# A change to a kernel

A Trainium2 kernel in raw Bass. Each change is traced through the code before it is run; then its result is given, and at the end why.

## The inputs

From the reference program:

~~~python
kernel_name = 'mk_adaln_ffn_d4_seqx_r4_2518c5'
~~~

The reference program's inputs, by name, type and shape:

~~~text
x: float32 [4, 512, 512]
fside_BxSxS_0: float32 [4, 512, 512]
cond_512: float32 [4, 128]
L0_cond_w: float32 [512]
L0_cond_u: float32 [512]
L0_ffn_w1: float32 [2048, 512]
L0_ffn_b1: float32 [2048]
L0_ffn_ln_g: float32 [2048]
L0_ffn_ln_b: float32 [2048]
L0_ffn_w2: float32 [512, 2048]
L0_ffn_b2: float32 [512]
L1_cond_w: float32 [512]
L1_cond_u: float32 [512]
L1_ffn_w_up: float32 [1024, 512]
L1_ffn_w_down: float32 [512, 1024]
L2_cond_w: float32 [512]
L2_cond_u: float32 [512]
L2_ffn_W_gate: float32 [8, 512]
L2_ffn_w_gate_proj: float32 [8, 512, 256]
L2_ffn_w_up_proj: float32 [8, 512, 256]
L2_ffn_w_down_proj: float32 [8, 256, 512]
L3_cond_w: float32 [512]
L3_cond_u: float32 [512]
L3_ffn_SU_ug: float32 [512]
L3_ffn_SU_dp: float32 [2048]
L3_ffn_Wscale_ug: float32 [4096]
L3_ffn_Wscale_dp: float32 [512]
L3_ffn_W_up: float32 [2048, 512]
L3_ffn_W_gate: float32 [2048, 512]
L3_ffn_W_down: float32 [512, 2048]
~~~

## The kernel

This version passes the check below. Parts that the changes do not touch are left out, as marked.

~~~python
from contextlib import ExitStack
import concourse.bass as bass
from concourse import mybir
F32 = mybir.dt.float32
F32R = mybir.dt.float32r
BF16 = mybir.dt.bfloat16
F16 = mybir.dt.float16
U32 = mybir.dt.uint32
ALU = mybir.AluOpType
ACT = mybir.ActivationFunctionType
AXIS = mybir.AxisListType
ds = bass.ds
P = 128
LAYERS = 4
BATCH, TIME, CH = 4, 512, 512
TOK = BATCH * TIME
CT = CH // P
# ... lines 18 to 23 stand in the diff
NCHUNK = 8
HT = CHUNK // P
GU = CT * CHUNK
DN = HT * CH
WCOLS = 2 * GU + DN
# ... lines 29 to 32 left out
ROUTE_CONSTANTS = (("before", P), ("number", P), ("index", EXPERTS), ("lane", 1), ("token", TILES), ("of_expert", EXPERTS), ("block_of_expert", 1))
ROUTE_COLS = sum(width for _, width in ROUTE_CONSTANTS)
# ... lines 35 to 46 left out
    def at(self, i):
        return self.sem, self.start + (i + 1) * self.step
# ... lines 49 to 51 left out
class Core:
# ... lines 53 to 69 left out
    def sb(self, scope, name, shape, dtype):
        return scope.enter_context(self.nc.sbuf_tensor(name, shape, dtype))
    def pair(self, scope, name, shape, dtype):
        return [self.sb(scope, f"{name}{s}", shape, dtype) for s in range(2)]
    def banks(self, scope, name, shape, dtype=F32):
        return scope.enter_context(self.nc.psum_tensor(name, shape, dtype))
# ... lines 76 to 79 left out
class Tables:
    def __init__(self, core, scope, c, d, bank):
        self.c, self.d, self.bank, self.events = c, d, bank, core.event
        sb = lambda n, k: core.sb(scope, n, [P, k], F32)
# ... lines 84 to 86 left out
        self.loaded, self.constants, self.tf_sum = core.event("tab_loaded", 16), core.event("tab_constants"), core.event("tab_cond_sum")
# ... lines 88 to 93 left out
    def cond_sum(self, eng):
        eng.wait_ge(*self.loaded.at(4))
        eng.wait_ge(*self.constants.at(0))
        eng.matmul(self.bank[:, 0:BATCH], self.c["ones"][:, :], self.cond[:, :], start=True, stop=True).then_inc(*self.tf_sum.inc)
    def functions(self, eng):
        eng.wait_ge(*self.constants.at(0))
# ... lines 100 to 105 left out
    def set_constants(self, eng):
# ... lines 107 to 114 left out
        eng.memset(c["ones"][:, :], 1.0).then_inc(*self.constants.inc)
# ... lines 116 to 118 left out
        eng.tensor_copy(c["H128"][:, :], self.h128[:, :])
# ... lines 120 to 144 left out
class WholeTransform:
# ... lines 146 to 154 left out
    def product(self, eng, i, p):
        eng.wait_ge(*self.loaded[p].at(i // 2))
        if i >= 1:
            eng.wait_ge(*self.out_done.at(i - 1))
        eng.matmul(self.bank[:, :], self.h[:, :], self.a[p][:, :], start=True, stop=True).then_inc(*self.multiplied.inc)
    def evacuate(self, eng, i, p):
# ... lines 161 to 163 left out
        eng.activation(self.out[p][:, :], self.bank[:, :], ACT.Copy).then_inc(*self.out_done.inc)
# ... lines 165 to 187 left out
class Wkv:
    def __init__(self, core, scope, c, d, out, layer, slots, gate=None, preloads=(), banks=(),
                 first=0, count=UNITS, tiles=None, added=()):
        self.preloads, self.layer, self.c, self.banks = preloads, layer, c, banks
        self.core, self.slots, self.gate, self.count = core, slots, gate, count
# ... lines 193 to 206 left out
    def E(self, name):
        return self.e.setdefault(name, self.core.event(self.tag + name))
# ... lines 209 to 321 left out
    def den_on_tensor(self, eng, i, p):
# ... lines 323 to 326 left out
        if i >= 1:
            eng.wait_ge(*self.E("num_out" if len(self.banks) == 1 and "num" not in self.added else "den_out").at(i - 1))
        parts = (self.eu, self.fd) if "both" in self.added else (self.eu, self.fd, self.bd)
        for t, part in enumerate(parts):
# ... lines 331 to 340 left out
        for t, part in enumerate((self.k, self.fn, self.bn)):
# ... lines 342 to 383 left out
    def take_den(self, eng, i, p):
        fd = self.fd[p][:, :]
        eng.wait_ge(*self.done("den", i))
        eng.activation(fd, self.banks[0][:, :] if self.banks else fd, ACT.Relu, bias=self.c["minus_tiny"][:, :]).then_inc(*self.E("den_out").inc)
# ... lines 388 to 393 left out
        eng.activation(r0, fd, ACT.Ln, bias=self.c["tiny"][:, :]).then_inc(*self.E("ln").inc)
    def take_num(self, eng, i, p):
        eng.wait_ge(*self.E("num").at(i))
        eng.activation(self.fn[p][:, :], self.banks[-1][:, :], ACT.Copy).then_inc(*self.E("num_out").inc)
# ... lines 398 to 400 left out
        eng.activation(r0, r0, ACT.Exp, scale=-1.0).then_inc(*self.E("recip").inc)
# ... lines 402 to 404 left out
    def newton(self, eng, i, p):
# ... lines 406 to 409 left out
        eng.scalar_tensor_tensor(fd, fd, 2.0, r0, ALU.subtract, ALU.mult).then_inc(*self.E("newton").inc)
    def quotient(self, eng, i, p):
        fn, fd = self.fn[p][:, :], self.fd[p][:, :]
        eng.wait_ge(*self.E("newton").at(i))
        eng.wait_ge(*(self.E("num_out").at(i) if self.banks and "num" not in self.added else self.done("num", i)))
        eng.scalar_tensor_tensor(fn, fn, self.neg_gain[:, ds(i, 1)], fd, ALU.mult, ALU.mult).then_inc(*self.E("ratio").inc)
    def gated(self, eng, i, p):
        fn = self.fn[p][:, :]
        eng.wait_ge(*self.E("ratio").at(i))
        eng.tensor_tensor(fn, self.gate[:, ds(i * TIME, TIME)], fn, ALU.mult).then_inc(*self.E("gated").inc)
    def store(self, eng, i, p):
        eng.wait_ge(*self.E("ratio" if self.gate is None else "gated").at(i))
# ... lines 422 to 427 left out
def front(core, c, d, z_out, down_mid):
# ... lines 429 to 431 left out
    E = lambda n: e.setdefault(n, core.event(f"front_{n}"))
# ... lines 433 to 436 left out
    with ExitStack() as s:
        gate = core.sb(s, "gate", [P, CT * TOK], F32)
# ... lines 439 to 460 left out
        def _(eng):
# ... lines 462 to 488 left out
        def _(eng):
# ... lines 490 to 509 left out
        def _(eng):
            def gates(slabs):
                for k in slabs:
                    eng.wait_ge(*x_in.at(k))
                    eng.activation(gate[:, k * TOK:(k + 1) * TOK], c["x"][:, k, :], ACT.Sigmoid).then_inc(*gate_done.inc)
                eng.preload_act_table_set(EXP_LN_TABLES)
# ... lines 516 to 540 left out
        def _(eng):
# ... lines 542 to 585 left out
def layer0(core, c, d, z_in, wkv_out, tern):
    nc = core.nc
    e = {}
    def E(name):
        return e.setdefault(name, core.event(f"l0_{name}"))
# ... lines 591 to 599 left out
    with ExitStack() as s:
        pair = lambda n, w, dt=F32: core.pair(s, f"l0_{n}_", [P, w], dt)
# ... lines 602 to 607 left out
        diag = [core.sb(s, "l0_diag", [P, P], F32)] * 2
# ... lines 609 to 617 left out
        w = Wkv(core, s, c, d, wkv_out, 1, 2, preloads=("recip",),
                banks=[core.banks(s, f"l0_wkv{k}", [P, TIME]) for k in range(2)])
# ... lines 620 to 624 left out
        def _(eng):
# ... lines 626 to 655 left out
        def _(eng):
# ... lines 657 to 680 left out
            def up(i, p):
# ... lines 682 to 688 left out
            def cols_of_q2(i, p):
                eng.wait_ge(*E("qm2").at(i))
                eng.wait_ge(*E("silu").at(up_to_last(i + 2)))
# ... lines 692 to 728 left out
        def _(eng):
# ... lines 730 to 736 left out
            def q1_cols(i, p):
                eng.wait_ge(*E("cols_of_q1").at(i))
                if i >= 2:
                    eng.wait_ge(*E("up").at(i - 2))
                eng.activation(qt1[p][:, :], p_t[:, :], ACT.Identity, bias=c["neg_of_half"][:, :]).then_inc(*E("qt1").inc)
            def diagonal(i, p):
                eng.wait_ge(*E("rdq1").at(i))
                if i >= 1:
                    eng.wait_ge(*E("up").at(i - 1))
                eng.activation(diag[p][:, :], c["ident"][:, :], ACT.Identity, scale=rdq1[p][:, :]).then_inc(*E("diag").inc)
            def silu(i, p):
                eng.wait_ge(*E("up").at(i))
                eng.wait_ge(*E("dq1").at(i))
                if i >= 2:
                    eng.wait_ge(*E("t").at(i - 2))
                    eng.wait_ge(*E("ss3").at(i - 2))
                eng.activation(a[p][:, :], p_a[:, :], ACT.Silu, scale=dq1[p][:, :]).then_inc(*E("silu").inc)
            def gelu(i, p):
                eng.wait_ge(*E("silu").at(i))
# ... lines 756 to 807 left out
        def _(eng):
# ... lines 809 to 838 left out
            def inverse1(i, p):
                eng.wait_ge(*E("iv1").at(i))
                if i >= 2:
                    eng.wait_ge(*E("diag").at(i - 2))
# ... lines 843 to 862 left out
        def _(eng):
# ... lines 864 to 917 left out
            eng.tensor_copy(ident16[:, :], c["ident"][:, :]).then_inc(*ident16_ready.inc)
# ... lines 919 to 959 left out
def layer1(core, c, d, ratio, wkv_out, down_mid, down_full, load_up):
    nc = core.nc
    e = {}
    def E(name):
        return e.setdefault(name, core.event(f"l1_{name}"))
    OT = FF1 // P
    r_in = core.dma_event("l1_ratio_loaded")
    with ExitStack() as s:
        pair = lambda n, w, dt=F32: core.pair(s, f"l1_{n}_", [P, w], dt)
        col = lambda n: core.pair(s, f"l1_{n}_", [P, 1], F32)
        rt, gate = pair("rt", CH), pair("gate", CH)
# ... lines 971 to 978 left out
        p_u = core.banks(s, "l1_pu", [P, FF1])
        p_g = core.banks(s, "l1_pg", [P, FF1])
# ... lines 981 to 992 left out
        w = Wkv(core, s, c, d, wkv_out, 2, 2, preloads=("recip",), added=("both", "later", "num"),
                banks=[core.banks(s, "l1_wkv", [P, TIME])])
        block = s.enter_context(nc.Block())
        @block.sync
        def _(eng):
# ... lines 998 to 1020 left out
        def _(eng):
# ... lines 1022 to 1036 left out
            def up(i, p):
# ... lines 1038 to 1046 left out
                last.then_inc(*E("up").inc)
# ... lines 1048 to 1103 left out
        def _(eng):
# ... lines 1105 to 1110 left out
            def q1_cols(i, p):
                eng.wait_ge(*E("cols_of_q1").at(i))
                if i >= 2:
                    eng.wait_ge(*E("up").at(i - 2))
                eng.activation(qt1[p][:, :], p_t[:, :], ACT.Identity, bias=c["neg_of_half"][:, :]).then_inc(*E("qt1").inc)
            def relu_h(i, p):
                eng.wait_ge(*E("up").at(i))
                if i >= 2:
                    eng.wait_ge(*E("difference").at(i - 2))
                eng.activation(h[p][:, :], p_u[:, :], ACT.Relu).then_inc(*E("relu").inc)
# ... lines 1121 to 1123 left out
            def split_h(i, p):
# ... lines 1125 to 1129 left out
                eng.activation(hh[p][:, :], sums[p][:, :], ACT.Copy).then_inc(*E("hh").inc)
# ... lines 1131 to 1141 left out
            def gate_row(i, p):
                if i >= 2:
                    eng.wait_ge(*E("rows_of_z").at(i - 2))
                eng.activation(t3(gate[p][:, :]), x_tile(i), ACT.Sigmoid).then_inc(*E("gate").inc)
            def q2_cols(i, p):
# ... lines 1147 to 1149 left out
                eng.activation(qt2[p][:, :], p_u[:, :], ACT.Identity, bias=c["neg_of_half"][:, :]).then_inc(*E("qt2").inc)
# ... lines 1151 to 1180 left out
        def _(eng):
# ... lines 1182 to 1189 left out
        def _(eng):
            def gated(i, p):
                eng.wait_ge(*r_in[p].at(i // 2))
                eng.wait_ge(*E("gate").at(i))
                eng.tensor_tensor(z[p][:, :], gate[p][:, :], rt[p][:, :], ALU.mult).then_inc(*E("z").inc)
# ... lines 1195 to 1201 left out
            def differences(i, p):
# ... lines 1203 to 1206 left out
                eng.tensor_tensor(sums[p][:, FF1 // 2:], first, second, ALU.subtract).then_inc(*E("difference").inc)
# ... lines 1208 to 1239 left out
            def low_h(i, p):
# ... lines 1241 to 1243 left out
                eng.tensor_tensor(hl[p][:, :], sums[p][:, :], hh[p][:, :].bitcast(F32), ALU.subtract).then_inc(*E("hl").inc)
            def max2(i, p):
# ... lines 1246 to 1248 left out
                eng.tensor_reduce(m2[p][:, :], p_g[:, :], AXIS.X, ALU.max, apply_absolute_value=True).then_inc(*E("m2").inc)
# ... lines 1250 to 1255 left out
            eng.tensor_copy(ident16[:, :], c["ident"][:, :]).then_inc(*ident16_ready.inc)
            hadamard_blocks(eng, H_built, H, c["H128"], 1)
            for j in range(TILES + 4):
# ... lines 1259 to 1276 left out
                for i in due(j, 0, TILES):
                    gated(i, i % 2)
# ... lines 1279 to 1296 left out
class LayerStart:
    def __init__(self, core, scope, d, up_front):
        self.d, self.flat = d, up_front[:, :, :].rearrange("p k n -> p (k n)")
        self.raw = self.flat[:, 0:WCOLS]
        rows = [self.flat[:, WCOLS + t * CH:WCOLS + (t + 1) * CH] for t in range(TPB + CT + HT)]
        self.parts, self.g, self.h = rows[0:TPB], rows[TPB:TPB + CT], rows[TPB + CT:]
# ... lines 1303 to 1310 stand in the diff
                          (self.su[:, :, :].rearrange("p b t -> p (b t)"), "su_dp"), (self.su_ug[:, :], "su_ug")):
            eng.dma_start(dst, self.d[name]).then_inc(*self.in_.inc)
    def load_weights(self, eng, i):
        eng.dma_start(self.raw[:, 0:2 * GU], self.d["gated"][ds(i * (P // BATCH), P), :]).then_inc(*self.w_in.inc)
        eng.dma_start(self.raw[:, 2 * GU:].rearrange("p (h n) -> p h n", h=HT),
                      self.d["down3"][ds(i * (CHUNK // BATCH), CHUNK), :]
                      .rearrange("(h p) n -> p h n", p=P)).then_inc(*self.w2_in[i // BATCH % 2].inc)
class LayerInput:
    def __init__(self, core, scope, c, d, ratio, banks, spare, start):
        self.core, self.c, self.d, self.ratio = core, c, d, ratio
        self.zhi = core.sb(scope, "zhi3", [P, CT, TOK], F32R)
        self.zlo = core.sb(scope, "zlo3", [P, CT, TOK], F32R)
        self.g = start.g
# ... lines 1324 to 1330 stand in the diff
        self.gathered = core.queue_event("in3_gathered", 2 * TPB)
    def E(self, name):
        return self.e.setdefault(name, self.core.event(f"in3_{name}"))
    def high(self, i):
        return self.zhi[:, :, i * TIME:(i + 1) * TIME]
    def low(self, i):
        return self.zlo[:, :, i * TIME:(i + 1) * TIME]
    def x(self, n):
        return self.c["x"][:, n % CT, n // CT * TIME:(n // CT + 1) * TIME]
    def load_ratio(self, eng, i):
# ... lines 1341 to 1343 left out
        eng.dma_start(self.high(i).bitcast(F32), ratio[:, :, i * TIME:(i + 1) * TIME]).then_inc(*self.ratio_in[i].inc)
# ... lines 1345 to 1351 left out
    def diagonals(self, eng, i):
        if i >= 1:
            eng.wait_ge(*self.E("cols_of_y").at(CT * (i - 1) + CT - 1))
# ... lines 1355 to 1361 stand in the diff
        for t in range(TPB):
            eng.wait_ge(*self.gathered[i % 2 * TPB + t].at(i // 2 * 2 + 1))
# ... lines 1364 to 1405 stand in the diff
    def z(self, eng, n):
        k, g = n % CT, self.g[n % CT][:, :]
        if k == 0:
            eng.wait_ge(*self.ratio_in[n // CT].at(0))
# ... lines 1410 to 1419 stand in the diff
        self.residual(eng, n + 1)
# ... lines 1421 to 1437 stand in the diff
    def E(name, step=1):
        return e.setdefault(name, core.event(f"moe_{name}", step))
    ZRS, GATES, ROWS, ZTS, ZCS, HS, OUTS = UNITS, 4, 7, 4, 3, 3, 3
    const_in = E("constants", 16)
# ... lines 1442 to 1445 left out
    DOWN_PIECES, DOWN_PIECE = 4, HT * EXPERTS * CH // 4
# ... lines 1447 to 1450 left out
    with ExitStack() as s:
        up_back = core.sb(s, "moe_up_back", [P, CT // 2, EXPERTS * WCOL], F32)
        up = [t[:, k, :] for t in (up_front, up_back) for k in range(CT // 2)]
        down_w = core.sb(s, "moe_down", [P, HT * EXPERTS * CH], F32)
        turn = core.sb(s, "rt_turn", [P, CT, P + EXPERTS], F32)
        consts = core.sb(s, "rt_consts", [P, ROUTE_COLS], F32)
        columns_of, at = {}, 0
        for name, width in ROUTE_CONSTANTS:
            columns_of[name], at = consts[:, at:at + width], at + width
        before, number, index, lane = (columns_of[n] for n in ("before", "number", "index", "lane"))
# ... lines 1461 to 1467 left out
        of_batch_sum, mask = core.sb(s, "rt_of_batch", [P, EXPERTS], F32), [small(f"mask{p}_", 8) for p in range(2)]
        apart = core.sb(s, "rt_apart", [P, TILES], F32)
        chosen, moved = (core.sb(s, f"rt_{n}", [P, 2, TILES, EXPERTS], F32) for n in ("chosen", "moved"))
        so_far = [core.sb(s, f"rt_so_far{b}", [P, EXPERTS], F32) for b in range(BATCH + 1)]
        weight, source = c["moe_weight"], c["moe_source"]
# ... lines 1473 to 1483 left out
        banks = [psum[:, k * 512:(k + 1) * 512] for k in range(8)]
        turned = psum[:, :].rearrange("p (t k n) -> p t k n", t=TPB, k=CT)
# ... lines 1486 to 1514 left out
        def _(eng):
            def load_ratio(n):
                eng.dma_start(zr[n][:, :], ratio[:, ds((n % CT * BATCH + n // CT) * TIME, TIME)]).then_inc(*ratio_in[n].inc)
            def load_up(k):
                eng.dma_start(up[CT // 2 + k], d["moe_up"][:, ds((CT // 2 + k) * EXPERTS * WCOL, EXPERTS * WCOL)]).then_inc(*back_in.inc)
# ... lines 1520 to 1548 left out
            eng.wait_ge(*E("x_plus_z").at(UNITS - 1))
            for j in range(TURNS + 2):
# ... lines 1551 to 1568 left out
                if j == TURNS:
                    eng.wait_ge(*E("gate_up").at(NB - 1))
# ... lines 1571 to 1576 left out
        def _(eng):
# ... lines 1578 to 1632 left out
            def gate_up(j):
                if j == 0:
                    eng.wait_ge(*up_in.at(UP_AHEAD - 1))
                    eng.wait_ge(*back_in.at(CT // 2 - 1))
                eng.wait_ge(*E("zc").at(j))
                if j >= 2:
                    eng.wait_ge(*E("silu").at(j - 2))
                    eng.wait_ge(*E("h").at(j - 2))
                for k in range(CT):
                    last = eng.matmul(p_gu[j % 2][:, :], zc[j % ZCS][:, k * P:(k + 1) * P], up[k][:, ds(columns[j], WCOL)],
                                      start=k == 0, stop=k == CT - 1)
                    if k == 1 and j + 1 < NB:
                        columns[j + 1] = column(j + 1)
                last.then_inc(*E("gate_up").inc)
# ... lines 1647 to 1722 left out
        def _(eng):
            def gate(n):
                if n >= GATES:
                    eng.wait_ge(*E("z").at(n - GATES))
                eng.activation(g[n % GATES][:, :], x_unit(n), ACT.Sigmoid).then_inc(*E("gate").inc)
            def weights():
                eng.wait_ge(*E("apart").at(0))
                for k, sign in ((0, 1.0), (1, -1.0)):
                    eng.activation(weight[:, :, k], apart[:, :], ACT.Sigmoid, scale=sign).then_inc(*E("weight").inc)
            def take_in_slot(b):
                eng.wait_ge(*E("in_slots").at(b))
                eng.activation(in_slot[:, b, :].rearrange("p (a n) -> p a n", a=2), p_slots[b], ACT.Copy).then_inc(*E("in_slot").inc)
            def rows(b):
# ... lines 1736 to 1738 left out
                for t in range(TPB):
# ... lines 1740 to 1744 left out
                    eng.activation(zrow[i % ROWS][:, :].rearrange("p (k n) -> p k n", k=CT), turned[:, t, :, 0:P], ACT.Copy).then_inc(*E("zrow").inc)
            def take_z(j):
                eng.wait_ge(*E("cols_of_z").at(j))
                if j >= ZCS:
                    eng.wait_ge(*E("gate_up").at(j - ZCS))
                eng.activation(zc[j % ZCS][:, :], p_zt[j % 2][:, :], ACT.Copy).then_inc(*E("zc").inc)
            def silu(j):
                eng.wait_ge(*E("gate_up").at(j))
                if j >= HS:
                    eng.wait_ge(*E("cols_of_h").at(j - HS))
                eng.activation(sg[j % HS][:, :], p_gu[j % 2][:, 0:EXP_H], ACT.Silu).then_inc(*E("silu").inc)
            def take_h(j):
# ... lines 1757 to 1759 left out
                eng.activation(hc[j % 2][:, :], p_ht[j % 2][:, 0:EXP_H], ACT.Copy).then_inc(*E("hc").inc)
            def out(j):
# ... lines 1762 to 1764 left out
                eng.activation(eo[j % OUTS][:, :], p_eo[j % 2][:, :], ACT.Copy).then_inc(*E("eo").inc)
# ... lines 1766 to 1833 left out
        def _(eng):
# ... lines 1835 to 1865 left out
        def _(eng):
            def z(n):
                eng.wait_ge(*ratio_in[n % ZRS].at(n // ZRS))
                eng.wait_ge(*E("gate").at(n))
# ... lines 1870 to 1914 left out
            def weights_apart():
                eng.tensor_tensor(apart[:, :], top[:, :, 0], top[:, :, 1], ALU.subtract).then_inc(*E("apart").inc)
            def tables():
                link = lambda ins: links(eng, ins, links.n)
                eng.wait_ge(*E("counts").at(0))
                eng.tensor_tensor(count[:, :], p_count[:, 0:EXPERTS], first_slot[:, :], ALU.subtract).then_inc(*E("counted").inc)
# ... lines 1921 to 1945 left out
            def hidden(j):
                eng.wait_ge(*E("silu").at(j))
                eng.tensor_tensor(sg[j % HS][:, :], p_gu[j % 2][:, EXP_H:], sg[j % HS][:, :], ALU.mult).then_inc(*E("h").inc)
# ... lines 1949 to 1952 left out
            eng.tensor_scalar(so_far[0][:, :], index, float(TOK // P), None, ALU.mult).then_inc(*E("so_far").inc)
            eng.tensor_scalar(first_slot[:, :], index, float(TOK), None, ALU.mult).then_inc(*E("first_slot").inc)
# ... lines 1955 to 1975 left out
            eng.wait_ge(*E("x_plus_z").at(UNITS - 1))
            w.set_ends(eng)
            for j in range(TURNS + 1):
# ... lines 1979 to 2010 left out
                for n in block_of(j, 0, 3):
                    hidden(n)
                for n in block_of(j, 0, 4):
                    hidden(n)
# ... lines 2015 to 2024 left out
    def over(eng, *what):
        for name in what:
# ... lines 2027 to 2031 left out
            elif name == "sources":
                eng.wait_ge(*E("sources").at(0))
                for k in range(2):
                    eng.wait_ge(*E("weight").at(k))
            elif name in ("ratio", "newton"):
                eng.wait_ge(*w.E(name).at(UNITS - 1))
# ... lines 2038 to 2040 left out
def gated_ffn(core, c, d, ratio, block, before, start):
    nc = core.nc
    e = {}
    def E(name, step=1):
        return e.setdefault(name, core.event(f"ffn3_{name}", step))
# ... lines 2046 to 2051 stand in the diff
        hf = start.h
        hh = [core.pair(s, f"ffn3_hh{t}_", [P, TIME], F32R) for t in range(HT)]
        hl = [core.pair(s, f"ffn3_hl{t}_", [P, TIME], F32R) for t in range(HT)]
        ws, su, out_s = start.ws, start.su, start.out_s
        gate_s = core.sb(s, "ffn3_gate_scale", [P, NCHUNK, BATCH], F32)
        up_s = core.sb(s, "ffn3_up_scale", [P, NCHUNK, BATCH], F32)
        gate_c = core.pair(s, "ffn3_gate_chunk", [P, HT], F32)
# ... lines 2059 to 2064 stand in the diff
            return parts[slot // BATCH][:, at:at + P]
        @block.sync
        def _(eng):
            def load(i, slot):
                if slot % BATCH:
                    return
                if i >= BATCH:
                    eng.wait_ge(*w_lo.at(i // BATCH - 1))
                start.load_weights(eng, i)
            def send_out(i, slot):
                if i >= N - BATCH:
                    eng.wait_ge(*E("x").at(i))
                    b = i - (N - BATCH)
# ... lines 2078 to 2080 left out
            for j in range(N + 6):
                if j == 1:
                    before(eng, "ratios")
                for i in due(j, 0, BATCH):
                    inp.load_ratio(eng, i)
                for i in due(j, 0, N):
                    if i:
                        load(i, i % U)
                for i in due(j, BATCH + 1, N):
                    send_out(i, i % U)
            eng.wait_ge(*out_sent.at(BATCH - 1))
        @block.scalar
        def _(eng):
            def high(i, slot):
                if slot % BATCH:
                    return
                eng.wait_ge(*w_in.at(i // BATCH))
                eng.wait_ge(*w2_in[slot // BATCH].at(i // U))
                if i >= U:
                    eng.wait_ge(*E("down").at(i - U + BATCH - 1))
# ... lines 2101 to 2106 stand in the diff
                    eng.wait_ge(*E(f"hh{t}").at(i - 1))
                    eng.wait_ge(*E(f"hl{t}").at(i - 1))
                if slot % BATCH == 0:
                    eng.wait_ge(*E("chunk_scale").at(i // BATCH))
                scale = gate_c[slot // BATCH][:, t:t + 1]
                eng.activation(hf[t], p_g[t][:, :], ACT.Silu, scale=scale).then_inc(*E(f"silu{t}").inc)
            def high_h(i, slot, t):
                eng.wait_ge(*E(f"h{t}").at(i))
                if i >= 2:
# ... lines 2116 to 2150 stand in the diff
                if slot % BATCH:
                    return
                eng.wait_ge(*w_hi.at(i // BATCH))
                eng.tensor_tensor(wl[slot // BATCH][:, :], raw[:, :], wh[slot // BATCH][:, :].bitcast(F32),
                                  ALU.subtract).then_inc(*w_lo.inc)
            def low_h(i, slot):
                for t in range(HT):
                    eng.wait_ge(*E(f"hh{t}").at(i))
                    eng.tensor_tensor(hl[t][slot % 2][:, :], hf[t], hh[t][slot % 2][:, :].bitcast(F32),
                                      ALU.subtract).then_inc(*E(f"hl{t}").inc)
            before(eng, "results", "sources")
            for b in range(BATCH):
                inp.gather(eng, b)
            for i in range(N):
                low_h(i, i % U)
                if i == 2:
                    low(BATCH, BATCH)
                if i % BATCH == 1 and i > BATCH and i + 3 < N:
                    low(i + 3, (i + 3) % U)
        @block.tensor
        def _(eng):
# ... lines 2172 to 2184 stand in the diff
                        n += 1
                last.then_inc(*E(done).inc)
            def gate_up(i, slot):
                for t in range(HT):
                    product(i, slot, "gate", t)
                    product(i, slot, "up", t)
# ... lines 2191 to 2196 stand in the diff
                    n = 0
                    for k in range(HT):
                        for w, h in ((wh, hh), (wh, hl), (wl, hh)):
                            last = eng.matmul(p_o[:, o, :], chunk_w(w, slot, "down", k, o), h[k][slot % 2][:, :],
# ... lines 2201 to 2245 stand in the diff
                    eng.wait_ge(*E("silu1").at(i - U + BATCH - 1))
                eng.tensor_copy(gate_c[slot // BATCH][:, :], gate_s[:, :, :].rearrange("p b t -> p (b t)")[:, ds(i, HT)]).then_inc(*E("chunk_scale").inc)
            def hidden(i, slot, t):
                eng.wait_ge(*E(f"up{t}").at(i))
                eng.wait_ge(*E(f"silu{t}").at(i))
                if i >= 1:
                    eng.wait_ge(*E(f"hl{t}").at(i - 1))
                    eng.wait_ge(*E(f"hh{t}").at(i - 1))
                scale = up_s[:, :, :].rearrange("p b t -> p (b t)")[:, ds(i - slot % BATCH + t, 1)]
                eng.scalar_tensor_tensor(hf[t], p_u[t][:, :], scale, hf[t],
                                         ALU.mult, ALU.mult).then_inc(*E(f"h{t}").inc)
            def add(i, slot):
                tb = slot % BATCH
                x = c["x"][:, :, tb * TIME:(tb + 1) * TIME]
                eng.wait_ge(*E("down").at(i))
                if i >= 1:
                    eng.wait_ge(*E("x").at(i - 1))
                for o in range(CT):
                    last = eng.scalar_tensor_tensor(x[:, o, :], p_o[:, o, :], out_s[:, o:o + 1], x[:, o, :],
                                                    ALU.mult, ALU.add)
                last.then_inc(*E("x").inc)
            def first_low():
                eng.wait_ge(*w_hi.at(0))
                eng.tensor_tensor(wl[0][:, :], raw[:, :], wh[0][:, :].bitcast(F32), ALU.subtract).then_inc(*w_lo.inc)
            inp.diagonals(eng, 0)
            before(eng, "results")
            link = Chain(core, "ffn_scales_chain", 1)
            eng.tensor_scalar(gate_s[:, :, 0:HT], ws[:, 1, :, :], CH ** -0.5, None, ALU.mult)
            eng.tensor_scalar(out_s[:, :], out_s[:, :], FF3 ** -0.5, None, ALU.mult)
            link(eng, eng.tensor_tensor(up_s[:, :, 0:HT], ws[:, 0, :, :], su[:, :, :], ALU.mult), 0)
# ... lines 2276 to 2308 stand in the diff
        core = Core(nc, ctx)
        ratio = nc.dram_tensor("ratio", [P, LAYERS * CT * TOK], F32).ap()
        down_mid, down_full = (nc.dram_tensor(n, [FF3, CH], F32).ap() for n in ("down3_mid", "down3_full"))
# ... lines 2312 to 2315 left out
        sb = lambda n, shape, dt=F32: core.sb(ctx, n, shape, dt)
        c = {
            "ident": sb("ident", [P, P]), "ones": sb("ones", [P, P]),
# ... lines 2319 to 2321 left out
            "H128": sb("H128", [P, P], F32R),
# ... lines 2323 to 2326 left out
        constants = sb("constants", [P, 7])
        for k, n in enumerate(("neg_round", "pos_round", "minus_half", "tiny", "minus_tiny", "neg_of_half", "pos_round16")):
            c[n] = constants[:, k:k + 1]
# ... lines 2330 to 2339 left out
        with ExitStack() as s:
# ... lines 2341 to 2343 left out
            for j, name in enumerate(("wut", "wdt")):
# ... lines 2345 to 2416 left out
~~~

## The check

Each version is built for the chip and then run in the instruction-level simulator with its race detector on. The run must end, and the outputs must be finite and agree with the reference within bounds. A version can fail by a data race, a semaphore race, a deadlock, NaN or inf, wrong values, a read of memory that it has not written, or a refusal by the build. The simulator fills memory that was never written with NaN and refuses most reads of bytes that still belong to an earlier tile.

## Change 1, to the kernel above

~~~diff
--- before.py
+++ after.py
@@ -18,6 +18,7 @@
 TILES = TOK // P
 TPB = TIME // P
 UNITS = CT * BATCH
+AS_MADE = (2, 0, 3, 1)
 FF0, FF1, FF3 = 2048, 1024, 2048
 EXPERTS, EXP_H = 8, 256
 CHUNK = EXP_H
@@ -1303,8 +1304,9 @@
         sb = lambda n, shape, dt=F32: core.sb(scope, n, shape, dt)
         self.ws, self.su = sb("ffn3_ws", [P, 2, NCHUNK, HT]), sb("ffn3_su", [P, NCHUNK, HT])
         self.out_s, self.su_ug = sb("ffn3_out_scale", [P, CT]), sb("in3_su", [P, CT])
-        self.minus_H = sb("in3_minus_H", [P, P], F32R)
-        self.diag = [[sb(f"in3_diag{k}_{t}", [P, P]) for t in range(TPB)] for k in range(2)]
+        diag = sb("in3_diag", [P, 2, TPB, P])
+        self.diag = [[diag[:, k, t, :] for t in range(TPB)] for k in range(2)]
+        self.spare = diag[:, 0, :, :].rearrange("p t n -> p (t n)")
         self.in_, self.w_in, self.w2_in = core.event("ffn3_constants", 16), core.event("ffn3_weights_loaded", 16), core.dma_event("ffn3_down_loaded")
     def load_scales(self, eng):
         for dst, name in ((self.ws[:, :, :, :].rearrange("p a b t -> p (a b t)"), "wscale_ug"), (self.out_s[:, :], "wscale_dp"),
@@ -1324,7 +1326,7 @@
         self.banks = banks
         self.ratio_in = [core.event(f"in3_ratio{b}", 16) for b in range(BATCH)]
         self.e = {}
-        self.minus_H, self.su, self.diag = start.minus_H, start.su_ug, start.diag
+        self.su, self.diag, self.spare = start.su_ug, start.diag, start.spare
         own = [start.parts, [core.sb(scope, f"in3_part{t}", [P, CH], F32)[:, :] for t in range(TPB)]]
         lent = [[spare[k][:, t * CH:(t + 1) * CH].bitcast(F32) for t in range(TPB)] for k in range(2)]
         self.parts = [own, lent]
@@ -1355,7 +1357,7 @@
         for t in range(TPB):
             for k in range(2):
                 weight = self.c["moe_weight"][:, i * TPB + t, k:k + 1]
-                last = eng.tensor_scalar(self.diag[k][t][:, :], self.c["ident"][:, :], weight, None, ALU.mult)
+                last = eng.tensor_scalar(self.diag[k][t], self.c["ident"][:, :], weight, None, ALU.mult)
         last.then_inc(*self.E("diag").inc)
     def cols_of_y(self, eng, i):
         eng.wait_ge(*self.E("diag").at(i))
@@ -1364,42 +1366,21 @@
             for o in range(CT):
                 for k in range(2):
                     last = eng.matmul(self.banks[:, o, t * P:(t + 1) * P], self.parts[i % 2][k][t][:, o * P:(o + 1) * P],
-                                      self.diag[k][t][:, :], start=k == 0, stop=k == 1)
+                                      self.diag[k][t], start=k == 0, stop=k == 1)
                 if t == TPB - 1:
                     last.then_inc(*self.E("cols_of_y").inc)
-    def fwht(self, eng, i):
-        eng.wait_ge(*self.E("minus_H").at(0))
-        eng.wait_ge(*self.E("x").at(CT * i + CT - 1))
-        for k in range(CT):
-            eng.wait_ge(*self.E("z_low").at(CT * i + k))
-            for j in range(CT):
-                h = self.minus_H if (k & j).bit_count() % 2 else self.c["H128"]
-                for t, part in enumerate((self.high(i), self.low(i))):
-                    last = eng.matmul(self.banks[:, j, :], h[:, :], part[:, k, :],
-                                      start=(k + t == 0), stop=(k == CT - 1 and t == 1))
-                if k == CT - 1:
-                    last.then_inc(*self.E("fwht").inc)
     def gate(self, eng, n):
         eng.wait_ge(*self.E("x").at(n))
         if n >= CT:
-            eng.wait_ge(*self.E("z_low").at(n - CT))
+            eng.wait_ge(*self.E("z_low").at(n // CT * CT - 1))
         eng.activation(self.g[n % CT][:, :], self.x(n), ACT.Sigmoid).then_inc(*self.E("gate").inc)
-    def z_high(self, eng, n):
-        eng.wait_ge(*self.E("z").at(n))
-        eng.activation(self.high(n // CT)[:, n % CT, :], self.g[n % CT][:, :], ACT.Copy).then_inc(*self.E("z_high").inc)
-    def gate_and_round(self, eng, i):
-        n = CT * i
-        self.gate(eng, n)
+    def gates(self, eng, i):
         for k in range(CT):
-            if k + 1 < CT:
-                self.gate(eng, n + k + 1)
-            self.z_high(eng, n + k)
-    def round_transformed(self, eng, i):
-        for j in range(CT):
-            eng.wait_ge(*self.E("fwht").at(CT * i + j))
-            eng.activation(self.high(i)[:, j, :], self.banks[:, j, :], ACT.Copy).then_inc(*self.E("high").inc)
-    def constants(self, eng):
-        eng.tensor_scalar(self.minus_H[:, :], self.c["H128"][:, :].bitcast(F32), -1.0, None, ALU.mult).then_inc(*self.E("minus_H").inc)
+            self.gate(eng, CT * i + k)
+    def z_high(self, eng, i):
+        for m, k in enumerate(AS_MADE):
+            eng.wait_ge(*self.E("outer").at(CT * i + m))
+            eng.activation(self.high(i)[:, k, :], self.transformed(k), ACT.Copy).then_inc(*self.E("z_high").inc)
     def residual(self, eng, n):
         eng.wait_ge(*self.E("cols_of_y").at(n))
         eng.tensor_tensor(self.x(n), self.x(n), self.banks[:, n % CT, :], ALU.add).then_inc(*self.E("x").inc)
@@ -1410,10 +1391,29 @@
         eng.wait_ge(*self.E("gate").at(n))
         ratio = self.high(n // CT)[:, k, :].bitcast(F32)
         eng.scalar_tensor_tensor(g, g, self.su[:, k:k + 1], ratio, ALU.mult, ALU.mult).then_inc(*self.E("z").inc)
-    def z_low(self, eng, n):
-        k, g = n % CT, self.g[n % CT][:, :]
-        eng.wait_ge(*self.E("z_high").at(n))
-        eng.tensor_tensor(self.low(n // CT)[:, k, :], g, self.high(n // CT)[:, k, :].bitcast(F32), ALU.subtract).then_inc(*self.E("z_low").inc)
+    def inner(self, eng, i, pair):
+        eng.wait_ge(*self.E("z").at(CT * i + 2 * pair + 1))
+        if pair:
+            eng.wait_ge(*self.E("inner").at(CT * i + 1))
+        even, odd = (self.g[2 * pair + k][:, :] for k in range(2))
+        apart = self.g[1] if pair else self.spare
+        eng.tensor_tensor(apart, even, odd, ALU.subtract).then_inc(*self.E("inner").inc)
+        eng.tensor_tensor(even, even, odd, ALU.add).then_inc(*self.E("inner").inc)
+    def transformed(self, k):
+        return self.g[(0, 1, 3, 2)[k]][:, :]
+    def outer(self, eng, i):
+        eng.wait_ge(*self.E("inner").at(CT * i + CT - 1))
+        g = [t[:, :] for t in self.g]
+        eng.tensor_tensor(g[3], g[0], g[2], ALU.subtract).then_inc(*self.E("outer").inc)
+        eng.tensor_tensor(g[0], g[0], g[2], ALU.add).then_inc(*self.E("outer").inc)
+        eng.wait_ge(*self.E("outer").at(CT * i + 1))
+        eng.tensor_tensor(g[2], self.spare, g[1], ALU.subtract).then_inc(*self.E("outer").inc)
+        eng.tensor_tensor(g[1], self.spare, g[1], ALU.add).then_inc(*self.E("outer").inc)
+    def z_low(self, eng, i):
+        for m, k in enumerate(AS_MADE):
+            eng.wait_ge(*self.E("z_high").at(CT * i + m))
+            eng.tensor_tensor(self.low(i)[:, k, :], self.transformed(k), self.high(i)[:, k, :].bitcast(F32),
+                              ALU.subtract).then_inc(*self.E("z_low").inc)
     def gated(self, eng, i):
         n = CT * i
         self.residual(eng, n)
@@ -1421,17 +1421,13 @@
         self.z(eng, n)
         self.residual(eng, n + 2)
         self.z(eng, n + 1)
-        self.z_low(eng, n)
         self.residual(eng, n + 3)
         self.z(eng, n + 2)
-        self.z_low(eng, n + 1)
+        self.inner(eng, i, 0)
         self.z(eng, n + 3)
-        self.z_low(eng, n + 2)
-        self.z_low(eng, n + 3)
-    def low_transformed(self, eng, i):
-        for j in range(CT):
-            eng.wait_ge(*self.E("high").at(CT * i + j))
-            eng.tensor_tensor(self.low(i)[:, j, :], self.banks[:, j, :], self.high(i)[:, j, :].bitcast(F32), ALU.subtract).then_inc(*self.E("low").inc)
+        self.inner(eng, i, 1)
+        self.outer(eng, i)
+        self.z_low(eng, i)
 def experts(core, c, d, ratio, ratio3, up_front, up_in, block, start):
     nc = core.nc
     e = {}
@@ -2046,6 +2042,8 @@
     N, U = NCHUNK * BATCH, 2 * BATCH
     w_in, w2_in, consts, out_sent = start.w_in, start.w2_in, start.in_, core.event("out_sent", 16)
     w_hi, w_lo = E("weights_hi"), E("weights_lo")
+    PIECES = 2 * GU // TIME
+    turned, turned_hi, turned_lo = E("weights_turned"), E("turned_hi"), E("turned_lo")
     with ExitStack() as s:
         raw, wh = start.raw, core.pair(s, "ffn3_wh", [P, WCOLS], F32R)
         wl = core.pair(s, "ffn3_wl", [P, WCOLS], F32R)
@@ -2059,6 +2057,8 @@
         p_g = [core.banks(s, f"ffn3_pg{t}", [P, TIME]) for t in range(HT)]
         p_u = [core.banks(s, f"ffn3_pu{t}", [P, TIME]) for t in range(HT)]
         p_o = core.banks(s, "ffn3_po", [P, CT, TIME])
+        p_w = [p_g[0], p_u[0], p_g[1], p_u[1]]
+        piece = lambda t, n: t[:, n * TIME:(n + 1) * TIME]
         inp = LayerInput(core, s, c, d, ratio, p_o, (wh[1], wl[1]), start)
         def chunk_w(parts, slot, which, k, o):
             at = {"gate": k * CHUNK, "up": GU + k * CHUNK, "down": 2 * GU + k * CH}[which] + o * P
@@ -2101,6 +2101,10 @@
                 elif i == BATCH:
                     eng.wait_ge(*inp.E("cols_of_y").at(UNITS - 1))
                 eng.activation(wh[slot // BATCH][:, :], raw[:, :], ACT.Copy).then_inc(*w_hi.inc)
+            def high_turned(m):
+                for n in range(PIECES):
+                    eng.wait_ge(*turned.at(PIECES * m + n))
+                    eng.activation(piece(wh[m % 2], n), p_w[n][:, :], ACT.Copy).then_inc(*turned_hi.inc)
             def silu(i, slot, t):
                 eng.wait_ge(*E(f"gate{t}").at(i))
                 if i >= 1:
@@ -2116,35 +2120,30 @@
                     eng.wait_ge(*E("down").at(i - 2))
                     eng.wait_ge(*E(f"hl{t}").at(i - 2))
                 eng.activation(hh[t][slot % 2][:, :], hf[t], ACT.Copy).then_inc(*E(f"hh{t}").inc)
+            def silu_and_high(i):
+                for t in range(HT):
+                    silu(i, i % U, t)
+                    high_h(i, i % U, t)
             high(0, 0)
-            inp.gate_and_round(eng, 0)
-            inp.round_transformed(eng, 0)
-            silu(0, 0, 0)
-            high_h(0, 0, 0)
-            inp.gate_and_round(eng, 1)
-            silu(0, 0, 1)
-            high_h(0, 0, 1)
-            inp.round_transformed(eng, 1)
-            silu(1, 1, 0)
-            high_h(1, 1, 0)
-            inp.gate_and_round(eng, 2)
-            silu(1, 1, 1)
-            high_h(1, 1, 1)
-            inp.round_transformed(eng, 2)
-            silu(2, 2, 0)
-            high_h(2, 2, 0)
-            inp.gate_and_round(eng, 3)
-            silu(2, 2, 1)
-            high_h(2, 2, 1)
-            inp.round_transformed(eng, 3)
+            high_turned(0)
+            inp.gates(eng, 0)
+            inp.z_high(eng, 0)
+            for i in range(1, BATCH):
+                inp.gates(eng, i)
+                silu_and_high(i - 1)
+                inp.z_high(eng, i)
             high(BATCH, BATCH)
-            for i in range(3, N):
+            for i in range(BATCH - 1, N):
                 for t in range(HT):
                     silu(i, i % U, t)
                 for t in range(HT):
                     high_h(i, i % U, t)
+                if i == BATCH - 1:
+                    high_turned(1)
                 if i % BATCH == 1 and i + 3 < N:
                     high(i + 3, (i + 3) % U)
+                if i % BATCH == 2 and i + 2 < N:
+                    high_turned((i + 2) // BATCH)
         @block.gpsimd
         def _(eng):
             def low(i, slot):
@@ -2172,13 +2171,15 @@
             def product(i, slot, which, t):
                 tok = slice(slot % BATCH * TIME, (slot % BATCH + 1) * TIME)
                 ps, free, done = (p_g[t], f"silu{t}", f"gate{t}") if which == "gate" else (p_u[t], f"h{t}", f"up{t}")
-                eng.wait_ge(*w_lo.at(i // BATCH))
+                eng.wait_ge(*turned_lo.at(PIECES * (i // BATCH) + PIECES - 1))
+                if i % BATCH == 3 and i >= BATCH and i + 1 < N:
+                    eng.wait_ge(*turned_lo.at(PIECES * (i // BATCH + 1) + p_w.index(ps)))
                 if i >= 1:
                     eng.wait_ge(*E(free).at(i - 1))
                 n = 0
-                for k in range(CT):
+                for m, k in enumerate(AS_MADE):
                     if i < BATCH:
-                        eng.wait_ge(*inp.E("low").at(CT * i + k))
+                        eng.wait_ge(*inp.E("z_low").at(CT * i + m))
                     for part, z in ((wh, inp.zhi), (wh, inp.zlo), (wl, inp.zhi)):
                         last = eng.matmul(ps[:, :], chunk_w(part, slot, which, k, t), z[:, k, tok],
                                           start=(n == 0), stop=(n == 3 * CT - 1))
@@ -2191,6 +2192,7 @@
             def down(i, slot):
                 for t in range(HT):
                     eng.wait_ge(*E(f"hl{t}").at(i))
+                eng.wait_ge(*w_lo.at(i // BATCH))
                 if i >= 1:
                     eng.wait_ge(*E("x").at(i - 1))
                 for o in range(CT):
@@ -2201,45 +2203,47 @@
                                               start=(n == 0), stop=(n == 3 * HT - 1))
                             n += 1
                 last.then_inc(*E("down").inc)
+            def turn_weights(m, i):
+                eng.wait_ge(*w_lo.at(m))
+                for n in range(PIECES):
+                    if i is not None:
+                        eng.wait_ge(*E(("silu", "h")[n % 2] + str(n // 2)).at(i))
+                    for t, part in enumerate((wh, wl)):
+                        last = eng.matmul(p_w[n][:, :], c["H128"][:, :], piece(part[m % 2], n), start=t == 0, stop=t == 1)
+                    last.then_inc(*turned.inc)
             def next_cols(i):
-                eng.wait_ge(*inp.E("low").at(CT * i - 1))
+                eng.wait_ge(*inp.E("x").at(CT * i - 1))
                 inp.cols_of_y(eng, i)
             before(eng, "zc", "h", "hc", "eo")
+            turn_weights(0, None)
             inp.cols_of_y(eng, 0)
-            inp.fwht(eng, 0)
-            product(0, 0, "gate", 0)
-            product(0, 0, "up", 0)
             next_cols(1)
-            product(0, 0, "gate", 1)
-            product(0, 0, "up", 1)
-            inp.fwht(eng, 1)
+            gate_up(0, 0)
             product(1, 1, "gate", 0)
+            next_cols(2)
             product(1, 1, "up", 0)
-            next_cols(2)
             product(1, 1, "gate", 1)
+            product(1, 1, "up", 1)
             eng.wait_ge(*inp.E("x").at(CT * 2 + CT - 1))
             down(0, 0)
-            product(1, 1, "up", 1)
-            eng.wait_ge(*E("x").at(0))
-            inp.fwht(eng, 2)
             product(2, 2, "gate", 0)
             product(2, 2, "up", 0)
+            eng.wait_ge(*E("x").at(0))
             next_cols(3)
             product(2, 2, "gate", 1)
+            product(2, 2, "up", 1)
             eng.wait_ge(*inp.E("x").at(CT * 3 + CT - 1))
             down(1, 1)
-            product(2, 2, "up", 1)
-            eng.wait_ge(*E("x").at(1))
-            inp.fwht(eng, 3)
             for i in range(3, N + 1):
                 if i < N:
                     gate_up(i, i % U)
-                if i == 3:
-                    eng.wait_ge(*inp.E("low").at(UNITS - 1))
                 down(i - 1, (i - 1) % U)
+                if i == BATCH - 1:
+                    turn_weights(1, i)
+                if i % BATCH == 2 and i >= BATCH and i + 2 < N:
+                    turn_weights((i + 2) // BATCH, i)
         @block.vector
         def _(eng):
-            inp.constants(eng)
             eng.wait_ge(*consts.at(3))
             def chunk_scale(i, slot):
                 if i >= U:
@@ -2276,33 +2280,34 @@
             eng.tensor_scalar(up_s[:, :, 0:HT], up_s[:, :, 0:HT], CH ** -0.5, None, ALU.mult).then_inc(*E("scales").inc)
             eng.wait_ge(*E("scales").at(0))
             chunk_scale(0, 0)
+            def low_turned(m):
+                for n in range(PIECES):
+                    eng.wait_ge(*turned_hi.at(PIECES * m + n))
+                    eng.tensor_tensor(piece(wl[m % 2], n), p_w[n][:, :], piece(wh[m % 2], n).bitcast(F32),
+                                      ALU.subtract).then_inc(*turned_lo.inc)
             first_low()
+            low_turned(0)
             inp.gated(eng, 0)
             inp.diagonals(eng, 1)
-            inp.low_transformed(eng, 0)
-            hidden(0, 0, 0)
-            inp.gated(eng, 1)
-            inp.diagonals(eng, 2)
-            hidden(0, 0, 1)
-            inp.low_transformed(eng, 1)
-            hidden(1, 1, 0)
-            inp.gated(eng, 2)
-            inp.diagonals(eng, 3)
-            add(0, 0)
-            hidden(1, 1, 1)
-            inp.low_transformed(eng, 2)
-            hidden(2, 2, 0)
-            inp.gated(eng, 3)
-            add(1, 1)
-            hidden(2, 2, 1)
-            inp.low_transformed(eng, 3)
-            for i in range(3, N + 1):
+            for i in range(1, BATCH):
+                inp.gated(eng, i)
+                if i + 1 < BATCH:
+                    inp.diagonals(eng, i + 1)
+                for t in range(HT):
+                    hidden(i - 1, i - 1, t)
+                if i >= 2:
+                    add(i - 2, i - 2)
+            for i in range(BATCH - 1, N + 1):
                 if i < N:
                     if i % BATCH == 0:
                         chunk_scale(i, i % U)
                     for t in range(HT):
                         hidden(i, i % U, t)
                 add(i - 1, (i - 1) % U)
+                if i == BATCH - 1:
+                    low_turned(1)
+                if i % BATCH == 2 and i >= BATCH and i + 2 < N:
+                    low_turned((i + 2) // BATCH)
 def build(nc, d, out):
     ctx = ExitStack()
     with ctx:
~~~

### Trace

1. Hunks in order.
- `AS_MADE = (2, 0, 3, 1)` is added.
- `LayerStart` drops `minus_H`, merges the diagonals into one `in3_diag` [P,2,4,128], and names its k=0 half `spare` (512 columns).
- `LayerInput` drops `fwht`, `round_transformed`, `low_transformed` and `constants`. It adds `inner`, `outer`, `transformed`, and a per-block `z_high` and `z_low`. `gate` waits on the last `z_low` of the previous block.
- `gated(i)` now ends with `inner`, `outer`, `z_low`.
- `gated_ffn` adds `turned`, `turned_hi`, `turned_lo`, and `p_w`, which aliases `p_g` and `p_u`.
- The scalar, tensor and vector schedules are rewritten, and `product` and `down` get new waits.

2. Sizes. GU = 4·256 = 1024, DN = 2·512 = 1024 and WCOLS = 3072. PIECES = 2048/512 = 4, so `p_w` has one [128,512] fp32 output of 2 KiB, one bank, per piece. Gate and up columns 0–2047 are turned, and down columns are not. `chunk_w` "up" starts at GU = 1024, inside the turned range. These fit.

3. Is the algebra the same? The removed `fwht` took minus H where `(k & j).bit_count()` is odd. New: spare = z0−z1, g0 = z0+z1, g1 = z2−z3, g2 = z2+z3. `outer` gives g3 = z0+z1−z2−z3 (j=2), g0 = the sum of all four (j=0), g2 = spare−g1 = z0−z1−z2+z3 (j=3) and g1 = spare+g1 (j=1). `transformed` maps k to g[(0,1,3,2)[k]], and the order made is 2, 0, 3, 1 = `AS_MADE`. The signs agree. The H128 factor moves to the weights through `matmul(p_w[n], H128, piece)`, which computes H128ᵀ·W; a symmetric Hadamard block gives the same product.

4. Does writing `spare` destroy a live diagonal? In `gated(i)`, `inner(…,0)` follows `residual(n+3)`, which waits `cols_of_y` n+3. That increment sits on the last matmul of the block (t = 3, o = 3, k = 1), and TensorE matmuls complete in program order. The diagonals of block i are therefore consumed. `diagonals(i+1)` comes after `outer` has issued its reads of `spare` on the same engine, and `z_low` has waited on their results through `z_high`. No overlap.

5. Is any in-place vector value read stale? `inner` pair 1 writes g[1] after `wait_ge(inner.at(CT*i+1))`, the second of the block's four increments. `outer` waits on the fourth. Its third instruction waits `outer.at(CT*i+1)` before rewriting g[2]. Each read after a write has a wait.

6. Weights of chunk 0. Scalar `high(0,0)` increments `w_hi`; vector `first_low` waits `w_hi.at(0)` and increments `w_lo`; tensor `turn_weights(0, None)` waits `w_lo.at(0)` and makes `turned` 1..4. Scalar `high_turned(0)` waits on each and increments `turned_hi`; vector `low_turned(0)` waits on that and raises `turned_lo` to 4. No engine in this chain waits backwards. `product(0,…)` waits `turned_lo.at(3)`, which covers both readers of each `p_w` bank.

7. Block 0 of the input. Tensor `cols_of_y(0)` feeds vector `residual` 0–3. Scalar `gates(0)` waits `x` 0–3, vector `z`, `inner` and `outer` run, scalar `z_high(0)` waits `outer` 0–3 and raises `z_high` to 4, and vector `z_low(0)` passes. Nothing stands between `gates(0)` and `z_high(0)` on scalar, so block 0 goes through. Vector then runs `diagonals(1)`; tensor `next_cols(1)` and `gate_up(0,0)` follow.

8. Loop trip i = 1, scalar queue:
`inp.gates(eng, 1)`, then `silu_and_high(0)`, then `inp.z_high(eng, 1)`.
Inside `silu_and_high(0)`, t = 0: `silu(0,0,0)` needs `gate0` = 1, which `gate_up(0,0)` supplies. Next `high_h(0,0,0)` issues `eng.wait_ge(*E(f"h{t}").at(i))`, so `h0` must reach 1.

9. Same trip, vector queue:
`inp.gated(eng, 1)`, then `inp.diagonals(eng, 2)`, then `hidden(0, 0, t)`.
The only increment of `h0` is in `hidden`: `.then_inc(*E(f"h{t}").inc)`. It stands after all of `gated(1)`. Can `gated(1)` finish by itself? Its last call is `z_low(eng, 1)`, whose first wait is `z_high.at(CT*1+0)`, requiring `z_high` = 5. Only scalar `inp.z_high(eng, 1)` produces the fifth increment, and step 8 places that behind `high_h(0,0,0)`.

10. So scalar holds at `h0` ≥ 1 with `z_high(1)` behind it, and vector holds at `z_high` ≥ 5 with `hidden(0,0,0)` behind it. Could another queue release either? The gpsimd code shown computes `low` and `low_h`, whose first `low_h(0)` waits `hh0`, itself behind `high_h`. Tensor waits at `product(1,1,"gate",0)` for `z_low.at(4)`, also stuck; sync only loads and sends. Neither semaphore has another producer in the printed lines. The removed schedule had `silu(0,0,0)` and `high_h(0,0,0)` before `gate_and_round(1)` on scalar, with `hidden(0,0,0)` before `gated(1)` on vector; the new vector order lost that pairing. Wait placement alone closes the cycle, and the timing of any engine cannot open it.

11. Remaining places, briefly. `turn_weights(1, 3)` waits on `silu`/`h` at 3 per bank, and `product(4,…)` waits `turned_lo.at(7)`. For later chunks, such as i = 6, `turn_weights(2, 6)` borrows the banks. `product(7,…)` has the `i % BATCH == 3` guard, `turned_lo.at(4·2 + index)`, before overwriting each bank. `high(8,0)` still waits `down.at(3)` before rewriting wh[0]. The lines of `gather` and part of `load_ratio` are left out and do not bear on the cycle.

12. Weighing. The algebra, the reuse of `spare`, and the sharing of the banks hold in the printed lines. The crossed order of `high_h(0,0,0)` / `z_high(1)` on scalar against `z_low(1)` / `hidden(0,0,0)` on vector is certain on every schedule and is met at the first trip of the loop. The forecast is that the kernel stops there for ever.

Verdict before the run: it deadlocks (chance of passing: 3 in 100).

### Result

The version deadlocked.

~~~text
DeadlockException: Deadlock detected!
simulate(): machine quiescent with 54 timeline(s) still parked — deadlock:
  core 0 I-12956: parked on SemWait { wait: SyncWait { sync_type: semaphore, id: 207, ant_name: Some("ffn3_weights_lo"), wait_mode: sem_ge_imm, wait_value: Some(2), wait_reg: None }, receive_overhead_ns: 0 }
  core 0 I-13027: parked on SemWait { wait: SyncWait { sync_type: semaphore, id: 232, ant_name: Some("ffn3_h0"), wait_mode: sem_ge_imm, wait_value: Some(1), wait_reg: None }, receive_overhead_ns: 8 }
  core 0 I-13784: parked on SemWait { wait: SyncWait { sync_type: semaphore, id: 233, ant_name: Some("ffn3_hh0"), wait_mode: sem_ge_imm, wait_value: Some(1), wait_reg: None }, receive_overhead_ns: 35 }
[cut]
~~~

## Trying a fix

Steps 8 to 10 found it: `ffn3_h0` at 1 is scalar's `high_h(0,0,0)`; `ffn3_hh0` at 1 is gpsimd's `low_h(0)` behind it; `ffn3_weights_lo` at 2 awaits chunk 1. The message is cut. Scalar must issue `z_high(i)` before `silu_and_high(i - 1)`, which matches vector's order.

~~~diff
--- before.py
+++ after.py
@@ -2131,6 +2131,6 @@
             for i in range(1, BATCH):
                 inp.gates(eng, i)
+                inp.z_high(eng, i)
                 silu_and_high(i - 1)
-                inp.z_high(eng, i)
             high(BATCH, BATCH)
             for i in range(BATCH - 1, N):
~~~

`z_high(i)` needs only `outer` of block i, which follows `gates(i)` and the columns already queued on tensor. Vector then leaves `gated(i)` and reaches `hidden(i - 1)`. The same order serves trips 2 and 3, where `add(0)` and `add(1)` come after their `down`. No count or buffer changes, and `g` and `hf` are separate rows. The remaining risk is a race or a value error in the turned weights that the deadlock hid. Chance of passing: 84 in 100.

The patched version passed the check.

The pass confirms that the swap ends the hang, and that the check finds no race or wrong value behind it; the patched version was not run on a chip. It cures the fault for all three trips of the block loop. It gives up one overlap: the first `silu` of a trip, with t = 0, which does not need `hidden(i - 1, ...)`, now stands behind `z_high(i)` and its waits for `outer`. The word "must" above is too strong: by the code, placing `hidden(i - 1, ...)` between `outer(i)` and `z_low(i)` on vector would break the same cycle (not run). No other printed place needs the mend.

## Why change 1 failed

The rule comes from the code: with in-order queues, a wait needs its increment to be reachable without that wait. Before the change both queues took the work in the same order, `high_h` and `hidden` of one half, then the rounding of block 1, then the other half. A chip would hang too (not run), since the Trainium skill's page on debugging hangs lists unsatisfiable dependencies and semaphore waits as a usual cause.

The trace in hindsight. The forecast was right, and by the real cause. Steps 8 to 10 decided it, and the recount agrees: `at(4)` asks for 5, and block 0 supplies 4. The printed part of the message shows scalar's wait for `h0` but not vector's wait for `z_high`; that one is read from the code, and the pass after the swap of scalar's two calls bears it out. The patched version changes only the scalar order, so it also settles, for the check, the algebra of step 3, the `spare` reuse of step 4, the in-place waits of step 5 and the bank sharing of step 11. The lines left out of `gather` and `load_ratio` did not carry the verdict.

To carry over. When a reschedule moves work on queues that wait on one another, write their orders side by side, and check that no wait stands ahead of an increment that another queue needs, directly or through further queues, before it can make the increment that this wait asks for.
